# A change to a kernel

A Trainium2 kernel in Tile. Each change is traced through the code before it is run; then its result is given, and at the end why.

## The kernel

This version passes the check below.

~~~python
from contextlib import ExitStack
import concourse.bass as bass
import concourse.tile as tile
from concourse import mybir
from concourse.bass import ds, ts
from concourse._compat import with_exitstack
F32 = mybir.dt.float32
I32 = mybir.dt.int32
AF = mybir.ActivationFunctionType
ALU = mybir.AluOpType
PSUM = bass.MemoryType.PSUM
P = 128
D = 64
EPS = 1e-8
CH = 512
S = 32
CD = 2 * CH
ROWS = 16
LAG = 10
XR = 8
TURNED = 2
ITEMS = 4
IDX = 3
PERIOD = 4
BY_SP = ((0, 0), (0, 3), (0, 6), (1, 3), (1, 6), (2, 3), (2, 6), (3, 0), (3, 3))
BY_ACT = ((0, 1), (0, 4), (1, 1), (1, 4), (1, 7), (2, 1), (2, 7), (3, 1), (3, 4))
GROUP = 32
AHEAD = 7
SLOTS = 5
LISTS = 4
SIDES = (0, 1, 3, 4, 6, 7)
ROW = 4 * D
U8 = mybir.dt.uint8
@with_exitstack
def din_kernel(
    ctx: ExitStack,
    tc: tile.TileContext,
    r_user: bass.AP,
    r_hist: bass.AP,
    r_item: bass.AP,
    r_cate: bass.AP,
    u_emb: bass.AP,
    i_emb: bass.AP,
    c_emb: bass.AP,
    au_W1: bass.AP,
    au_b1: bass.AP,
    au_alpha: bass.AP,
    au_W2: bass.AP,
    au_b2: bass.AP,
    W1: bass.AP,
    b1: bass.AP,
    alpha1: bass.AP,
    W2: bass.AP,
    b2: bass.AP,
    alpha2: bass.AP,
    W3: bass.AP,
    b3: bass.AP,
    out: bass.AP,
):
    nc = tc.nc
    L, B = r_hist.shape
    NT = B // P
    TD = 2 * CD // P
    ND = NT // TD
    V = i_emb.shape[0]
    A = au_W1.shape[1]
    Z1, Z2, ZO = W1.shape[1], W2.shape[1], W3.shape[1]
    ZA = P // 2
    ZB = Z1 - ZA
    STATS = nc.vector.BN_STATS_DIM
    const = ctx.enter_context(tc.tile_pool(name="const", bufs=1))
    small = ctx.enter_context(tc.tile_pool(name="small", bufs=2))
    psum = ctx.enter_context(tc.tile_pool(name="psum", bufs=1, space=PSUM))
    dram = ctx.enter_context(tc.tile_pool(name="dram", bufs=1, space=bass.MemoryType.DRAM))
    def make(name, *shape, dt=F32):
        return const.tile(list(shape), dt, name=name)
    def col(v):
        return v.rearrange("(p o) -> p o", o=1)
    def quarter(e, g, n=S):
        return slice((2 * e + g) * S, (2 * e + g) * S + n)
    px = [psum.tile([P, CD], F32, name=f"px{i}") for i in range(2)]
    pg = psum.tile([P, CD], F32, name="pg")
    py = psum.tile([P, CD], F32, name="py")
    rows = [make(f"rows{i}", P, TD, D) for i in range(ROWS)]
    hT = [make(f"hT{i}", P, CD) for i in range(TURNED)]
    xs = [make(f"xs{i}", P, CD) for i in range(XR)]
    itT = [make(f"itT{i}", P, CD) for i in range(ITEMS)]
    items = [dram.tile([P, CD], F32, name=f"items{c}") for c in range(ND)]
    cates = [dram.tile([P, CD], F32, name=f"cates{c}") for c in range(ND)]
    cur = [make(f"cur{c}", P, CD) for c in range(ND)]
    hm = make("hm", P, CD)
    total = py[:, :S]
    part = make("part", P, S)
    w = pg[:, :TD]
    itp = [make(f"itp{c}", P, CD) for c in range(ND)]
    uT, cT = itp[4:8], itp[:4]
    idx = [make(f"idx{i}", P, NT, dt=I32) for i in range(IDX)]
    ids = [idx[(i - 1) % IDX if i == 0 else (L + i - 1) % IDX] for i in range(2)]
    lists = make("lists", P, len(SIDES) * P, dt=I32)
    stats = [make(f"st{i}", P, 2 * ND, STATS) for i in range(3)]
    cate_ids = make("cate_ids", P, TD, dt=I32)
    rstds = [make(f"rs{i}", P, 1) for i in range(3)]
    shifts = [make(f"sh{i}", P, 1) for i in range(3)]
    def gather(dst, ids, n, table):
        nc.gpsimd.indirect_dma_start(
            out=dst[:, n, :],
            out_offset=None,
            in_=table,
            in_offset=bass.IndirectOffsetOnAxis(ap=ids, axis=0),
        )
    def load_ids(t, v):
        nc.sync.dma_start(t, v.rearrange("(p n) -> p n", n=NT))
    def load_hist_ids(i, l):
        load_ids(idx[i], r_hist[l])
    def by_tile(t, i):
        return t[:, ts(i, CH)].rearrange("p (n t) -> p n t", t=S)
    def transpose(dst, of, n0=0, n1=TD):
        for i in range(2):
            for e in range(2):
                nc.vector.transpose(by_tile(dst[ts(e, D)], i)[:, n0:n1], of[ts(i, D), n0:n1, ts(e, S)])
    def layer(dst, pairs, first=True, last=True):
        for i in range(2):
            for j, (lhsT, rhs) in enumerate(pairs):
                nc.tensor.matmul(
                    dst[:, ts(i, CH)], lhsT, rhs[:, ts(i, CH)],
                    start=(first and j == 0), stop=(last and j == len(pairs) - 1),
                    skip_group_check=not (first and last),
                )
    def root(dst, var):
        n, w = var.shape
        v = small.tile([P, 2], F32, tag="v", name="v")[:n, :w]
        t = small.tile([P, 2], F32, tag="t", name="t")[:n, :w]
        nc.vector.tensor_single_scalar(v, var, EPS, ALU.add)
        nc.vector.tensor_single_scalar(t.bitcast(I32), v.bitcast(I32), 1, ALU.logical_shift_right)
        nc.vector.tensor_scalar(dst.bitcast(I32), t.bitcast(I32), -1.0, float(0x5F3759DF), ALU.mult, ALU.add)
        for _ in range(4):
            nc.vector.tensor_mul(t, dst, dst)
            nc.vector.scalar_tensor_tensor(t, t, -0.5, v, ALU.mult, ALU.mult)
            nc.vector.scalar_tensor_tensor(dst, t, 1.5, dst, ALU.add, ALU.mult)
    blk_h = make("blk_h", P, P)
    blk_i = rows[-1][:, :2].rearrange("p n d -> p (n d)")
    blk_m = make("blk_m", P, P)
    au_w = rows[-2].rearrange("p n d -> p (n d)")[:, : 4 * A].rearrange("p (f a) -> p f a", f=4)
    au_bias = make("au_bias", P, 1)
    au_al = make("au_al", P, 1)
    au_1al = make("au_1al", P, 1)
    au_w2 = make("au_w2", P, 1)
    au_bias2 = make("au_bias2", P, 1)
    halves = [(0, S), (S, A - S)]
    PAST = A - S
    extra = make("extra", P, 1)
    others = make("others", P, 1)
    open_ = make("open", P, 1)
    place_of = rows[-1].rearrange("p n d -> p (n d)")[:, P : P + 1].bitcast(I32)
    slopes, over, made = (
        rows[-1].rearrange("p n d -> p (n d)")[:, i * P : i * P + n].rearrange("p (f a) -> p f a", a=A)
        for i, n in ((2, A), (3, A), (4, 5 * A))
    )
    def attention_weights():
        for t in (blk_h, blk_i, blk_m, au_bias, au_al, au_w2):
            nc.vector.memset(t, 0.0)
        nc.sync.dma_start(au_bias2, au_b2.partition_broadcast(P))
        nc.sync.dma_start(slopes, au_alpha.partition_broadcast(P))
        nc.sync.dma_start(over, au_W2.rearrange("a o -> (a o)").partition_broadcast(P))
        for e in range(2):
            w = au_W1.rearrange("(g d) a -> d g a", d=D)[e * S : (e + 1) * S]
            for g in range(2):
                r = quarter(e, g)
                nc.sync.dma_start(au_w[r], w)
                for q, (a0, n) in enumerate(halves):
                    c, a = quarter(q, g, n), slice(a0, a0 + n)
                    nc.vector.tensor_add(blk_h[r, c], au_w[r, 0, a], au_w[r, 2, a])
                    nc.vector.tensor_sub(blk_i[r, c], au_w[r, 1, a], au_w[r, 2, a])
                    nc.vector.tensor_copy(blk_m[r, c], au_w[r, 3, a])
        for g in range(2):
            for q, (a0, n) in enumerate(halves):
                r, a = quarter(q, g, n), slice(a0, a0 + n)
                nc.sync.dma_start(au_bias[r], col(au_b1)[a])
                nc.sync.dma_start(au_al[r], col(au_alpha)[a])
                nc.sync.dma_start(au_w2[r], au_W2[a])
        nc.vector.tensor_scalar(au_1al, au_al, -1.0, 1.0, ALU.mult, ALU.add)
        nc.vector.tensor_mul(au_1al, au_1al, au_w2)
    def extra_unit():
        nc.vector.tensor_single_scalar(place_of, place_of, P - 1 - S, ALU.bitwise_and)
        nc.vector.tensor_copy(extra, place_of)
        nc.vector.tensor_single_scalar(extra, extra, float(2 * S + PAST), ALU.is_equal)
        nc.vector.tensor_scalar(others, extra, -1.0, 1.0, ALU.mult, ALU.add)
        nc.vector.tensor_scalar_mul(open_, extra, 100.0)
        nc.vector.tensor_mul(slopes, slopes, over)
        nc.vector.tensor_mul(made[:, :4], au_w, slopes.to_broadcast([P, 4, A]))
        nc.sync.dma_start(over, au_b1.partition_broadcast(P))
        nc.vector.tensor_mul(made[:, 4:], slopes, over)
        sums = small.tile([P, 5], F32, tag="sums", name="sums")
        nc.vector.reduce_sum(sums, made, axis=mybir.AxisListType.X)
        for e in range(2):
            for g in range(2):
                r = quarter(e, g)
                c = slice((2 + g) * S + PAST, (2 + g) * S + PAST + 1)
                nc.vector.tensor_add(blk_h[r, c], sums[r, 0:1], sums[r, 2:3])
                nc.vector.tensor_sub(blk_i[r, c], sums[r, 1:2], sums[r, 2:3])
                nc.vector.tensor_copy(blk_m[r, c], sums[r, 3:4])
        nc.vector.scalar_tensor_tensor(au_bias, extra, sums[:, 4:5], au_bias, ALU.mult, ALU.add)
        nc.vector.tensor_add(au_1al, au_1al, extra)
    w1a = make("w1a", P, 4, P)
    w1b = make("w1b", P, 4, S)
    w2a = make("w2a", P, P)
    w2b = make("w2b", P, 4, P)
    w3 = make("w3", P, 2 * ZO)
    b1a = make("b1a", P, 1)
    b1b = make("b1b", S, 1)
    bias2 = make("bias2", P, 1)
    bias3 = make("bias3", P, ZO)
    ala, alb, al2 = make("ala", P, 1), make("alb", P, 1), make("al2", P, 1)
    al1a, al1b, al12 = make("al1a", P, 1), make("al1b", P, 1), make("al12", P, 1)
    same_a = make("same_a", P, P)
    same_b = make("same_b", P, P)
    rank = rows[-2].rearrange("p n d -> p (n d)")[:, 7 * P + 16 : 7 * P + 24].bitcast(I32)
    lanes, lane = (rows[-2].rearrange("p n d -> p (n d)")[:, (5 + i) * P : (6 + i) * P].bitcast(I32) for i in range(2))
    def head_weights():
        for t in (w1a, w1b, w2a, w2b, w3, bias2, al2):
            nc.vector.memset(t, 0.0)
        w1 = W1.rearrange("(f d) z -> d f z", d=D)
        for e in range(2):
            for g in range(2):
                r, d = quarter(e, g), ts(e, S)
                nc.sync.dma_start(w1a[r, :, ts(g, ZA)], w1[d, :, :ZA])
                nc.sync.dma_start(w1b[r, :, ts(g, ZB)], w1[d, :, ZA:])
        for g in range(2):
            nc.sync.dma_start(w2a[ts(g, ZA), g * ZA : g * ZA + Z2], W2[:ZA])
            nc.sync.dma_start(b1a[ts(g, ZA)], col(b1)[:ZA])
            nc.sync.dma_start(ala[ts(g, ZA)], col(alpha1)[:ZA])
            nc.sync.dma_start(b1b[ts(g, ZB)], col(b1)[ZA:])
            nc.sync.dma_start(bias2[g * ZA : g * ZA + Z2], col(b2))
            nc.sync.dma_start(al2[g * ZA : g * ZA + Z2], col(alpha2))
            nc.sync.dma_start(w3[g * ZA : g * ZA + Z2, ts(g, ZO)], W3)
            for j in range(4):
                r = slice(j * S + g * ZB, j * S + (g + 1) * ZB)
                nc.sync.dma_start(w2b[r, j, g * ZA : g * ZA + Z2], W2[ZA:])
                nc.sync.dma_start(alb[r], col(alpha1)[ZA:])
        nc.sync.dma_start(bias3, b3.partition_broadcast(P))
    def head_numbers():
        for t, u in ((ala, al1a), (alb, al1b), (al2, al12)):
            nc.vector.tensor_scalar(u, t, -1.0, 1.0, ALU.mult, ALU.add)
        for t, n in ((same_a, ZA), (same_b, ZB)):
            nc.vector.tensor_single_scalar(lane, lanes, n - 1, ALU.bitwise_and)
            nc.vector.tensor_copy(t, lane)
            nc.vector.tensor_scalar(t, t, 0.0, n / P, ALU.is_equal, ALU.mult)
    flat = i_emb.rearrange("v d -> (v d)").bitcast(U8)
    def list_of(l):
        r = l % LISTS * S
        return lists[r : r + 1]
    def load_list(l):
        of = list_of(l).rearrange("o (s p) -> o s p", p=P)
        v = r_hist[ds(l, 1)].rearrange("l (p c n) -> l c p n", c=ND, n=TD)[:, :, :, TD - 1]
        for s in range(0, len(SIDES), 2):
            nc.sync.dma_start(of[:, s : s + 2], v[:, SIDES[s] : SIDES[s] + 2])
    def scale_list(l):
        nc.vector.tensor_scalar_mul(list_of(l), list_of(l), ROW)
    class Queue:
        def __init__(self, name, engine, queue, tiles):
            self.name, self.engine, self.queue, self.tiles = name, engine, queue, tiles
            self.slots = [make(f"{name}_rows{i}", P, D) for i in range(SLOTS)]
            self.landed = [tc.alloc_semaphore(f"{name}_landed{i}") for i in range(SLOTS)]
            self.total = L * len(tiles) // PERIOD
            self.rate = P * len(tiles) / (PERIOD * ND)
            self.done = 0
            self.at = None
        def tile(self, l, c):
            p, t = divmod(l, PERIOD)
            return p * len(self.tiles) + self.tiles.index((t, c)) if (t, c) in self.tiles else None
        def until(self, k):
            return min(self.total * P, max(0, int((k + AHEAD) * self.rate)))
        def pump(self, upto):
            while self.done < upto:
                m, r = divmod(self.done, P)
                if r % GROUP == 0:
                    p, t = divmod(m, len(self.tiles))
                    l, c = self.tiles[t]
                    j = SIDES.index(c) * P + r
                    _, self.at = nc.values_load_multi_w_load_instructions(
                        list_of(p * PERIOD + l)[:, j : j + GROUP],
                        engines=(self.engine,), min_val=0, max_val=ROW * (V - 1),
                        skip_runtime_bounds_check_because="the DMA checks the address against the table",
                    )
                row = flat[ds(self.at[r % GROUP], ROW)].rearrange("(o d) -> o d", o=1)
                dst = self.slots[m % SLOTS].bitcast(U8)[r : r + 1]
                dma = self.queue.dma_start(dst, row).then_inc(self.landed[m % SLOTS], 16)
                tc.no_tile_sem_insts.add(dma.ins.name)
                tc.add_to_no_dep_group(f"{self.name}{m}", dma.ins)
                self.done += 1
        def take(self, m):
            fence = self.queue.wait_ge(self.landed[m % SLOTS], 16 * P)
            tc.declare_fence(fence.ins, group=f"{self.name}{m}")
            self.queue.sem_clear(self.landed[m % SLOTS])
            return self.slots[m % SLOTS]
    by_sync = Queue("sp", mybir.EngineType.SP, nc.sync, BY_SP)
    by_scalar = Queue("act", mybir.EngineType.Activation, nc.scalar, BY_ACT)
    queues = (by_sync, by_scalar)
    def side(k):
        for q in queues:
            m = q.tile(*divmod(k, ND))
            if m is not None:
                return q, m
    def fetch(k):
        l, c = divmod(k, ND)
        for n in range(TD - (side(k) is not None)):
            j = c * TD + n
            gather(rows[k % ROWS], idx[l % IDX][:, j : j + 1], n, i_emb)
    def place(k, taken):
        if taken is not None:
            nc.scalar.copy(rows[k % ROWS][:, TD - 1], taken)
    def gate(k, between):
        i = k // ND % 3
        nc.scalar.activation(pg, xs[k % XR], AF.Sigmoid, bias=shifts[i], scale=rstds[i])
        between()
    def weights(k):
        nc.vector.scalar_tensor_tensor(py, pg, au_1al, xs[k % XR], ALU.mult, ALU.mult)
        nc.vector.transpose(pg, py)
        nc.vector.reduce_sum(total, pg.rearrange("p (n a) -> p n a", a=S), axis=mybir.AxisListType.X)
        nc.vector.tensor_copy(part[P // 2 :], total[P // 2 :])
        for i in range(2):
            for g in range(2):
                nc.vector.scalar_tensor_tensor(
                    w[quarter(i, g)],
                    total[quarter(0, g), ts(i, TD)], au_bias2[quarter(0, g)], part[quarter(1, g), ts(i, TD)],
                    ALU.add, ALU.add,
                )
    def weigh(k):
        of = py.rearrange("p (n d) -> p n d", d=D)
        if k < ND:
            of = cur[k].rearrange("p (n d) -> p n d", d=D)
        nc.vector.tensor_mul(of, rows[k % ROWS], w.unsqueeze(2).to_broadcast([P, TD, D]))
        if k >= ND:
            nc.vector.tensor_add(cur[k % ND], py, cur[k % ND])
    def hidden(k):
        nc.vector.tensor_add(xs[k % XR], px[k % 2], itp[k % ND])
    def measure(k):
        l, c = divmod(k, ND)
        for i in range(2):
            nc.vector.bn_stats(stats[l % 3][:, 2 * c + i, :], xs[k % XR][:, ts(i, CH)])
    def turn(k):
        transpose(hT[k % TURNED], rows[k % ROWS])
        nc.scalar.copy(py, hT[k % TURNED])
    def load_items(k):
        nc.sync.dma_start(itT[k % ITEMS], items[k % ND])
    def product(k):
        layer(px[k % 2], [(blk_h, hT[k % TURNED])], last=False)
        nc.vector.tensor_mul(hm, py, itT[k % ITEMS])
        layer(px[k % 2], [(blk_m, hm)], first=False)
    def moments(l):
        i = l % 3
        mv = small.tile([P, 2], F32, tag="mv", name="mv")
        nc.vector.bn_aggr(mv, stats[i].rearrange("p c s -> p (c s)"))
        other = small.tile([P, 2], F32, tag="other", name="other")
        for q in range(2):
            for g in range(2):
                nc.vector.tensor_copy(other[quarter(q, g)], mv[quarter(q, 1 - g)])
        total = small.tile([P, 2], F32, tag="total", name="total")
        nc.vector.tensor_add(total, mv, other)
        mean = small.tile([P, 1], F32, tag="mean", name="mean")
        nc.vector.tensor_scalar_mul(mean, total[:, 0:1], 0.5)
        dev = small.tile([P, 1], F32, tag="dev", name="dev")
        nc.vector.tensor_sub(dev, mv[:, 0:1], mean)
        half = small.tile([P, 1], F32, tag="half", name="half")
        nc.vector.tensor_scalar_mul(half, total[:, 1:2], 0.5)
        var = small.tile([P, 1], F32, tag="var", name="var")
        nc.vector.scalar_tensor_tensor(var, dev, dev, half, ALU.mult, ALU.add)
        root(rstds[i], var)
        nc.vector.tensor_mul(rstds[i], rstds[i], others)
        nc.vector.scalar_tensor_tensor(shifts[i], mean, -1.0, rstds[i], ALU.mult, ALU.mult)
        nc.vector.tensor_add(shifts[i], shifts[i], open_)
    K = L * ND
    def step(k):
        def has(j):
            return 0 <= j < K
        def some(n):
            by_scalar.pump(min(by_scalar.done + n, by_scalar.until(k + 1)))
        if has(k + 2):
            load_items(k + 2)
        if has(k):
            l, c = divmod(k, ND)
            if c == 0 and l + 2 < L:
                load_hist_ids((l + 2) % IDX, l + 2)
            if c == 0 and l + 2 == L:
                load_ids(ids[1], r_user)
            if c == 1 and l + 2 < L:
                load_list(l + 2)
            fetch(k)
            q, m = side(k) or (None, None)
            taken = q and q.take(m)
        by_sync.pump(by_sync.until(k + 1))
        norm = has(k - 3) and (k - 3) % ND == ND - 1
        if has(k - LAG) and not norm:
            gate(k - LAG, lambda: some(5))
        if has(k):
            place(k, taken)
        if has(k - 1):
            turn(k - 1)
        if has(k - 3):
            hidden(k - 3)
            measure(k - 3)
        if norm:
            moments((k - 3) // ND)
            some(20)
            if has(k - LAG):
                gate(k - LAG, lambda: some(5))
        by_scalar.pump(by_scalar.until(k + 1))
        if has(k - 1):
            product(k - 1)
        if has(k - LAG):
            weights(k - LAG)
            weigh(k - LAG)
        if has(k) and k % ND == ND - 2 and k // ND + 2 < L:
            scale_list(k // ND + 2)
    NK = -(-c_emb.shape[0] // P)
    flat_tile = lambda t: t.rearrange("p n d -> p (n d)")
    numbers = cur[0][: 2 * ND]
    chosen = [cur[1 + i][: 2 * ND].rearrange("r (j m) -> r j m", m=P) for i in range(2)]
    equal = [t[:, ts(h, CH)] for t in (*cur[3:5], hm) for h in range(2)]
    spread = [cur[5 + i].rearrange("p (k g m) -> p k g m", g=2, m=P) for i in range(2)]
    of_row = flat_tile(rows[14])[:, 7 * P : 7 * P + NK]
    turns_of_equal = iter(range(10**6))
    def category_numbers():
        raw = numbers.bitcast(I32)
        for i in range(2):
            nc.sync.dma_start(
                raw[i * ND : (i + 1) * ND].rearrange("c (p n) -> c p n", n=TD),
                r_cate.rearrange("(p c n) -> c p n", c=ND, n=TD)[:, ts(i, D)],
            )
        for t in spread:
            nc.vector.memset(t, 0.0)
        for k in range(NK):
            n = min(P, c_emb.shape[0] - k * P)
            for g in range(2):
                nc.sync.dma_start(
                    spread[k // 4][:n, k % 4, g].rearrange("p (e h d) -> p e h d", e=2, h=2)[:, :, g],
                    c_emb[k * P : k * P + n].rearrange("p (e d) -> p e d", e=2),
                )
        nc.scalar.copy(numbers, raw)
        for j in range(2 * ND):
            nc.vector.tensor_scalar(
                chosen[j // ND][:, j % ND],
                lanes[: 2 * ND, j : j + 1].to_broadcast([2 * ND, P]), float(P), None, ALU.is_equal,
            )
        nc.vector.tensor_copy(of_row, rank)
    def category(c, i):
        to = py[:, ts(i, CH)]
        r = i * ND + c
        for g in range(2):
            said = pg[:, ts(g, CH)]
            nc.tensor.matmul(
                said.rearrange("p (n t) -> p n t", t=S), chosen[r // ND][:, r % ND],
                numbers.rearrange("r (g t n) -> r g n t", g=2, n=TD)[:, g],
                start=True, stop=True,
            )
            for k in range(NK):
                ones = equal[next(turns_of_equal) % len(equal)]
                nc.vector.tensor_scalar(ones, said, of_row[:, k : k + 1], None, ALU.is_equal)
                nc.tensor.matmul(
                    to, spread[k // 4][:, k % 4, g], ones,
                    start=(g == 0 and k == 0), stop=(g == 1 and k == NK - 1),
                )
        nc.scalar.copy(xs[c % XR][:, ts(i, CH)], to)
    def before(k):
        for q in queues:
            q.pump(q.until(k + 1))
    with tc.manual_schedule():
        load_ids(ids[0], r_item)
        for l in range(min(2, L)):
            load_hist_ids(l, l)
            load_list(l)
        nc.sync.dma_start(cate_ids, r_cate.rearrange("(p n) -> p n", n=NT)[:, (ND - 1) * TD :])
        nc.gpsimd.iota(lanes, pattern=[[1, P]], base=P, channel_multiplier=-1)
        nc.gpsimd.iota(rank, pattern=[[P, NK]], base=0, channel_multiplier=1)
        nc.gpsimd.iota(place_of, pattern=[[1, 1]], base=0, channel_multiplier=1)
        category_numbers()
        attention_weights()
        extra_unit()
        for l in range(min(2, L)):
            scale_list(l)
        head_weights()
        halves_of = [(c, i) for c in range(ND - 1) for i in range(2)]
        for c in range(ND + 1):
            if c < ND:
                for n in range(TD):
                    j = c * TD + n
                    gather(rows[c], ids[0][:, j : j + 1], n, i_emb)
            else:
                for n in range(TD):
                    gather(rows[c], cate_ids[:, n : n + 1], n, c_emb)
            if c:
                it = itT[(c - 1) % ITEMS]
                transpose(it, rows[c - 1])
                nc.sync.dma_start(items[c - 1], it)
                layer(px[c % 2], [(blk_i, it)])
                nc.scalar.activation(itp[c - 1], px[c % 2], AF.Identity, bias=au_bias)
            if c < ND:
                category(*halves_of.pop(0))
            before(c - ND - 1)
        for k in range(2):
            load_items(k)
        head_numbers()
        for k, half in enumerate(halves_of):
            category(*half)
            before(k - 1)
        transpose(xs[ND - 1], rows[ND])
        for c in range(ND):
            nc.sync.dma_start(cates[c], xs[c % XR])
        for q in queues:
            assert q.done <= SLOTS * P
    za = [xs[(K - XR + c) % XR] for c in range(ND)]
    spare = [rows[(K + j) % ROWS] for j in range(ROWS)]
    flat_rows = [flat_tile(t) for t in spare]
    zb = flat_rows[4:6]
    res = [
        flat_rows[3][:, i * 4 * TD * ZO : (i + 1) * 4 * TD * ZO].rearrange("p (i n o) -> p i n o", i=4, n=TD)
        for i in range(2)
    ]
    pz = [px[K % 2], px[(K + 1) % 2], pg, py]
    zst = [make(f"zst{i}", P, n, STATS) for i, n in enumerate((2 * ND, 4, 2 * ND))]
    def measure_head(i, j, t):
        for h in range(2):
            nc.vector.bn_stats(zst[i][:, 2 * j + h, :], t[:, ts(h, CH)])
    def head_fetch(c):
        for n in range(TD):
            i = c * TD + n
            gather(spare[c % 4], ids[1][:, i : i + 1], n, u_emb)
    LATE = 12
    def head_layer(pairs, first, last):
        layer(pz[1][:S], [(w1b[:, f], t) for f, t in pairs], first=first, last=last)
        layer(pz[0], [(w1a[:, f], t) for f, t in pairs], first=first, last=last)
    def head_known(c):
        head_layer(((2, cT[c % 4]), (1, itT[(K + c) % ITEMS])), True, False)
    def head_sums(c):
        transpose(hT[c % TURNED], cur[c].rearrange("p (n d) -> p n d", d=D))
        head_layer(((3, hT[c % TURNED]),), False, False)
    def head_users(c):
        for n0, n1 in ((0, LATE), (LATE, TD)) if c == ND - 1 else ((0, TD),):
            transpose(uT[c % 4], spare[c % 4], n0, n1)
        head_layer(((0, uT[c % 4]),), False, True)
        nc.scalar.activation(zb[c // 4][ts(c % 4, S)], pz[1][:S], AF.Identity, bias=b1b)
        nc.scalar.activation(za[c], pz[0], AF.Identity, bias=b1a)
    def head_measure(c):
        if c % 4 == 3:
            measure_head(1, c // 4, zb[c // 4])
        measure_head(0, c, za[c])
    def head_load(c):
        head_fetch(c)
        nc.sync.dma_start(cT[c % 4], cates[c])
        load_items(K + c)
    with tc.manual_schedule():
        for k in range(K):
            step(k)
        first_weighed = LAG - ND
        for c in range(first_weighed + 1):
            head_load(c)
            step(K + c)
        head_known(0)
        for c in range(ND):
            k = K - ND + c
            if c:
                weights(k)
                weigh(k)
            if c + 1 < ND:
                gate(k + 1, lambda: None)
            if c + first_weighed + 1 < ND:
                head_load(c + first_weighed + 1)
            if c:
                head_measure(c - 1)
            head_sums(c)
            head_users(c)
            if c + 1 < ND:
                head_known(c + 1)
        head_measure(ND - 1)
        def head_moments(parts):
            n = len(parts)
            mv = small.tile([P, n, 2], F32, tag=f"hmv{n}", name="hmv")
            for j, (i, _) in enumerate(parts):
                nc.vector.bn_aggr(mv[:, j], zst[i].rearrange("p c s -> p (c s)"))
            for j, (_, same) in enumerate(parts):
                nc.tensor.matmul(pg[:, j : j + 1], same, mv[:, j, 0:1], start=True, stop=True)
            mean = small.tile([P, n], F32, tag=f"hmean{n}", name="hmean")
            nc.vector.tensor_copy(mean, pg[:, :n])
            dev = small.tile([P, n], F32, tag=f"hdev{n}", name="hdev")
            nc.vector.tensor_sub(dev, mv[:, :, 0], mean)
            nc.vector.tensor_mul(dev, dev, dev)
            nc.vector.tensor_add(dev, dev, mv[:, :, 1])
            for j, (_, same) in enumerate(parts):
                nc.tensor.matmul(py[:, j : j + 1], same, dev[:, j : j + 1], start=True, stop=True)
            rstd = small.tile([P, n], F32, tag=f"hrstd{n}", name="hrstd")
            root(rstd, py[:, :n])
            shift = small.tile([P, n], F32, tag=f"hshift{n}", name="hshift")
            nc.vector.scalar_tensor_tensor(shift, mean, -1.0, rstd, ALU.mult, ALU.mult)
            return [(rstd[:, j : j + 1], shift[:, j : j + 1]) for j in range(n)]
        temps = [hm, *flat_rows[6:8]]
        turns = iter(range(1000))
        def dice(dst, z, norm, al1, al):
            p = temps[next(turns) % len(temps)]
            nc.scalar.activation(p, z, AF.Sigmoid, bias=norm[1], scale=norm[0])
            nc.vector.tensor_scalar(p, p, al1, al, ALU.mult, ALU.add)
            nc.vector.tensor_mul(dst, p, z)
        z2 = flat_rows[8:]
        na, nb = head_moments([(0, same_a), (1, same_b)])
        ab = uT[:2]
        def second(c):
            nc.scalar.activation(z2[c], pz[c % 4], AF.Identity, bias=bias2)
            measure_head(2, c, z2[c])
        def first(c):
            dice(cur[c], za[c], na, al1a, ala)
            if c % 4 == 0:
                dice(ab[c // 4], zb[c // 4], nb, al1b, alb)
        first(0)
        for c in range(ND):
            if c + 1 < ND:
                first(c + 1)
            for h in range(2):
                cols = ts(h, CH)
                nc.tensor.matmul(pz[c % 4][:, cols], w2a, cur[c][:, cols], start=True, stop=False)
                nc.tensor.matmul(pz[c % 4][:, cols], w2b[:, c % 4], ab[c // 4][:, cols], start=False, stop=True)
            if c:
                second(c - 1)
        second(ND - 1)
        (n2,) = head_moments([(2, same_a)])
        def answer(g):
            nc.vector.transpose(xs[(K - 1 - g) % XR], pz[2 * g])
            r = xs[(K - 1 - g) % XR].rearrange("p (i n m) -> p i n m", i=2, m=S)
            for i in range(2):
                nc.vector.tensor_add(
                    res[g][:, 2 * i : 2 * i + 2],
                    r[:, i, :, : 2 * ZO].rearrange("p n (g o) -> p g n o", o=ZO),
                    bias3.unsqueeze(1).unsqueeze(1).to_broadcast([P, 2, TD, ZO]),
                )
            for q in range(4):
                (nc.sync, nc.scalar)[q % 2].dma_start(
                    out.rearrange("(b t n) o -> t b n o", t=S, n=NT)[:, :, ts(4 * g + q, TD)],
                    res[g][ts(q, S)],
                )
        for c in range(ND):
            g, q = divmod(c, 4)
            dice(cur[c], z2[c], n2, al12, al2)
            layer(pz[2 * g][q * S : q * S + 2 * ZO], [(w3, cur[c])])
        for g in range(2):
            answer(g)
_INS = ["r_user", "r_hist", "r_item", "r_cate"] + [
    "L0_rec_" + n
    for n in (
        "u_emb i_emb c_emb au_W1 au_b1 au_alpha au_W2 au_b2 W1 b1 alpha1 W2 b2 alpha2 W3 b3".split()
    )
]
def kernel(**inputs):
    import numpy as np
    from concourse import bacc
    from concourse.bass_utils import run_bass_kernel_spmd
    nc = bacc.Bacc("TRN2", target_bir_lowering=False, num_devices=1)
    arrays, args = {}, []
    for name in _INS:
        a = np.ascontiguousarray(inputs[name])
        arrays[f"in_{name}"] = a
        args.append(
            nc.dram_tensor(f"in_{name}", a.shape, mybir.dt.from_np(a.dtype), kind="ExternalInput").ap()
        )
    shape = (inputs["r_user"].shape[0], inputs["L0_rec_W3"].shape[1])
    args.append(nc.dram_tensor("out_0", shape, F32, kind="ExternalOutput").ap())
    with tile.TileContext(nc) as tc:
        din_kernel(tc, *args)
    r = run_bass_kernel_spmd(nc, [arrays], core_ids=[0])
    return r.results[0]["out_0"]
~~~

## The check

Each version is built for the chip and then run in the instruction-level simulator with its race detector on. The run must end, and the outputs must be finite and agree with the reference within bounds. A version can fail by a data race, a semaphore race, a deadlock, NaN or inf, wrong values, a read of memory that it has not written, or a refusal by the build. The simulator fills memory that was never written with NaN and refuses most reads of bytes that still belong to an earlier tile. Tile gives a tile its slot at its first write; tiles of one tag take their slots in the order in which the code first writes them, while other ready work may be reordered; a deadlock over slots is found when the kernel is built. The race detector takes semaphore waits and drains, with what follows from them, as order. Queue order serves between TensorE's matmuls and transposes, except in the row-tile case below; on another engine it does not order a compute instruction's write after an earlier compute instruction's read, whatever the distance. It also counts as data races, when nothing orders them, two engines on one PSUM bank and 32-partition quadrant, reads included; two matmuls from different row tiles of one tiling mode into one bank and quadrant; and two Pool instructions in which different Q7 cores both read or both write the same 16 partitions, the cores being counted from each operand's start partition. A wait on an engine's compute instruction covers its earlier compute instructions. Most reads of SBUF or PSUM bytes last written under another tensor's name are refused, padding included.

## Change 1, to the kernel above

~~~diff
--- before.py
+++ after.py
@@ -21,14 +21,13 @@
 TURNED = 2
 ITEMS = 4
 IDX = 3
-PERIOD = 4
-BY_SP = ((0, 0), (0, 3), (0, 6), (1, 3), (1, 6), (2, 3), (2, 6), (3, 0), (3, 3))
-BY_ACT = ((0, 1), (0, 4), (1, 1), (1, 4), (1, 7), (2, 1), (2, 7), (3, 1), (3, 4))
+PERIOD = 2
+BY_SP = ((1, 7),)
 GROUP = 32
-AHEAD = 7
-SLOTS = 5
+AHEAD = 8
+SLOTS = 3
 LISTS = 4
-SIDES = (0, 1, 3, 4, 6, 7)
+SIDES = (7,)
 ROW = 4 * D
 U8 = mybir.dt.uint8
 @with_exitstack
@@ -137,6 +136,7 @@
             nc.vector.tensor_mul(t, dst, dst)
             nc.vector.scalar_tensor_tensor(t, t, -0.5, v, ALU.mult, ALU.mult)
             nc.vector.scalar_tensor_tensor(dst, t, 1.5, dst, ALU.add, ALU.mult)
+    same = make("same", P, P)
     blk_h = make("blk_h", P, P)
     blk_i = rows[-1][:, :2].rearrange("p n d -> p (n d)")
     blk_m = make("blk_m", P, P)
@@ -250,12 +250,14 @@
         r = l % LISTS * S
         return lists[r : r + 1]
     def load_list(l):
-        of = list_of(l).rearrange("o (s p) -> o s p", p=P)
-        v = r_hist[ds(l, 1)].rearrange("l (p c n) -> l c p n", c=ND, n=TD)[:, :, :, TD - 1]
-        for s in range(0, len(SIDES), 2):
-            nc.sync.dma_start(of[:, s : s + 2], v[:, SIDES[s] : SIDES[s] + 2])
+        if any(t == l % PERIOD for t, _ in BY_SP):
+            of = list_of(l).rearrange("o (s p) -> o s p", p=P)
+            v = r_hist[ds(l, 1)].rearrange("l (p c n) -> l c p n", c=ND, n=TD)[:, :, :, TD - 1]
+            for s, c in enumerate(SIDES):
+                nc.sync.dma_start(of[:, s : s + 1], v[:, c : c + 1])
     def scale_list(l):
-        nc.vector.tensor_scalar_mul(list_of(l), list_of(l), ROW)
+        if any(t == l % PERIOD for t, _ in BY_SP):
+            nc.vector.tensor_scalar_mul(list_of(l), list_of(l), ROW)
     class Queue:
         def __init__(self, name, engine, queue, tiles):
             self.name, self.engine, self.queue, self.tiles = name, engine, queue, tiles
@@ -294,8 +296,7 @@
             self.queue.sem_clear(self.landed[m % SLOTS])
             return self.slots[m % SLOTS]
     by_sync = Queue("sp", mybir.EngineType.SP, nc.sync, BY_SP)
-    by_scalar = Queue("act", mybir.EngineType.Activation, nc.scalar, BY_ACT)
-    queues = (by_sync, by_scalar)
+    queues = (by_sync,)
     def side(k):
         for q in queues:
             m = q.tile(*divmod(k, ND))
@@ -309,10 +310,9 @@
     def place(k, taken):
         if taken is not None:
             nc.scalar.copy(rows[k % ROWS][:, TD - 1], taken)
-    def gate(k, between):
+    def gate(k):
         i = k // ND % 3
         nc.scalar.activation(pg, xs[k % XR], AF.Sigmoid, bias=shifts[i], scale=rstds[i])
-        between()
     def weights(k):
         nc.vector.scalar_tensor_tensor(py, pg, au_1al, xs[k % XR], ALU.mult, ALU.mult)
         nc.vector.transpose(pg, py)
@@ -340,7 +340,7 @@
             nc.vector.bn_stats(stats[l % 3][:, 2 * c + i, :], xs[k % XR][:, ts(i, CH)])
     def turn(k):
         transpose(hT[k % TURNED], rows[k % ROWS])
-        nc.scalar.copy(py, hT[k % TURNED])
+        layer(py, [(same, hT[k % TURNED])])
     def load_items(k):
         nc.sync.dma_start(itT[k % ITEMS], items[k % ND])
     def product(k):
@@ -373,15 +373,13 @@
     def step(k):
         def has(j):
             return 0 <= j < K
-        def some(n):
-            by_scalar.pump(min(by_scalar.done + n, by_scalar.until(k + 1)))
-        if has(k + 2):
-            load_items(k + 2)
+        if has(k + 1):
+            load_items(k + 1)
         if has(k):
             l, c = divmod(k, ND)
-            if c == 0 and l + 2 < L:
+            if c == 4 and l + 2 < L:
                 load_hist_ids((l + 2) % IDX, l + 2)
-            if c == 0 and l + 2 == L:
+            if c == 4 and l + 2 == L:
                 load_ids(ids[1], r_user)
             if c == 1 and l + 2 < L:
                 load_list(l + 2)
@@ -391,7 +389,7 @@
         by_sync.pump(by_sync.until(k + 1))
         norm = has(k - 3) and (k - 3) % ND == ND - 1
         if has(k - LAG) and not norm:
-            gate(k - LAG, lambda: some(5))
+            gate(k - LAG)
         if has(k):
             place(k, taken)
         if has(k - 1):
@@ -401,10 +399,8 @@
             measure(k - 3)
         if norm:
             moments((k - 3) // ND)
-            some(20)
             if has(k - LAG):
-                gate(k - LAG, lambda: some(5))
-        by_scalar.pump(by_scalar.until(k + 1))
+                gate(k - LAG)
         if has(k - 1):
             product(k - 1)
         if has(k - LAG):
@@ -443,6 +439,7 @@
                 lanes[: 2 * ND, j : j + 1].to_broadcast([2 * ND, P]), float(P), None, ALU.is_equal,
             )
         nc.vector.tensor_copy(of_row, rank)
+        nc.vector.tensor_single_scalar(same, lanes, float(P), ALU.is_equal)
     def category(c, i):
         to = py[:, ts(i, CH)]
         r = i * ND + c
@@ -497,8 +494,7 @@
             if c < ND:
                 category(*halves_of.pop(0))
             before(c - ND - 1)
-        for k in range(2):
-            load_items(k)
+        load_items(0)
         head_numbers()
         for k, half in enumerate(halves_of):
             category(*half)
@@ -562,7 +558,7 @@
                 weights(k)
                 weigh(k)
             if c + 1 < ND:
-                gate(k + 1, lambda: None)
+                gate(k + 1)
             if c + first_weighed + 1 < ND:
                 head_load(c + first_weighed + 1)
             if c:
~~~

### Trace

1. The diff, hunk by hunk.
- Constants: `PERIOD` 4 to 2, one queue tile `BY_SP = ((1, 7),)`, `AHEAD` 7 to 8, `SLOTS` 5 to 3, `SIDES = (7,)`. These touch `lists` (now [128, 128] I32), `sp_rows0..2`, the `sp_landed0..2` semaphores, and the last gather column of some tiles.
- New const tile `same`, [128, 128] F32.
- `load_list` and `scale_list` act only for lists with `l % 2 == 1`, with one DMA of one [1, 1, 128] piece.
- The ACT queue is gone, with its slots, semaphores and pumps (`some`, `between`).
- `gate` loses its callback.
- `turn` fills `py` (PSUM) by TensorE with `same` in place of the ScalarE copy.
- `step`: items load one step ahead instead of two, and `load_hist_ids` and `load_ids(ids[1], ...)` move from `c == 0` to `c == 4`. `load_list(l + 2)` stays at `c == 1`.
- `category_numbers` writes `same` from `lanes`.
- The preamble loads items only for k = 0.
- The tail calls `gate(k + 1)`.

2. Dimensions. `TD = 2 * 1024 // 128` = 16. `uT = itp[4:8]`, the old side number 7 and `r_cate...[:, ts(i, D)]` fit ND = 8 (B = 16384). L is not printed. The old totals `L * 9 // 4` must cover every tile that is taken, which holds only where L is a multiple of 4. With PERIOD 2, the total is L/2 tiles, exactly the number of odd lists.

3. Space. The five `act_rows` slots and two `sp_rows` slots free 7 × 256 B per partition. `lists` falls from 3072 B to 512 B, and `same` adds 512 B. The sum shrinks, so no space refusal follows.

4. `same`: is it written before its first read, and is it an identity? `iota(lanes, pattern=[[1, P]], base=P, channel_multiplier=-1)` gives 128 + j - p, and `is_equal` with 128.0 gives 1 at j = p. It is written in `category_numbers()`, before any `turn`. The I32 input with an F32 output has the same form as `chosen`. `lanes` is a view of `rows[-2]`, columns 640 to 767, and is live at that point. `au_w` takes columns 0 to 4A of the same buffer, and `lanes` was already read from there by `head_numbers` in the base code. This closes.

5. `turn` now runs `layer(py, [(same, hT)])`: two matmuls of 512 columns, one bank each, each with start and stop set. `product` then reads `py` once on VectorE against `itT` in SBUF, so one PSUM input. The engine change brings a TensorE write after VectorE reads of `py` in `weigh(k - LAG)` of the step before. Both are tracked tile accesses, and no semaphore exclusion applies to them. The operand is legal: SBUF stationary and moving, PSUM output.

6. Items. Step k loads `itT[(k + 1) % 4]`, and `product(k)` runs in step k + 1. The preamble supplies k = 0 and step 0 supplies k = 1. The last step with `has(k + 1)` is K - 2, loading K - 1, read in step K. `head_load(c)` loads K + c as before. Each read has its write.

7. History ids. List l + 2 lands in `idx[(l + 2) % 3]`, the slot of list l - 1, whose last gather was at step 8l - 1. The load is now at step 8l + 4, and the first use is at 8l + 16. `ids[1] = idx[L % 3]` is loaded at l = L - 2, c = 4, and the last list in that slot, L - 3, is finished. This closes.

8. Queue rate. `rate = 128 * 1 / (2 * 8)` = 8 rows per step, and `until(k) = (k + 8) * 8`. In the preamble, `before(-1)` gives until(0) = 64, and the six remaining halves end with `before(4)`, until(5) = 104. The assert limit is 3 × 128 = 384, so it holds.

9. Is tile m complete when taken? It is taken at step 16m + 15. The step before pumped to until(16m + 15) = 128m + 184, above 128(m + 1). The semaphore reaches 128 × 16 = 2048, which meets `wait_ge(..., 16 * P)`. Tile 0 is taken at step 15, when 184 rows are issued.

10. Slot reuse. Rows of tile m + 3 start when (k + 9) × 8 > 128m + 384, that is k ≥ 16m + 40. The clear was at 16m + 15 and the `place` copy in the same step. No increment of the next user falls before the clear.

11. Does each list exist when the pump reads its ids? The reader is `list_of(p * PERIOD + l)[:, j : j + GROUP]` at `r % GROUP == 0`. Tile m uses p = m, l = 1, so list 2m + 1. The first read comes when done = 128m and the pump goes beyond it.
- m = 0: list 1, row 32. The preamble runs `load_list(1)` and `scale_list(1)` before the first non-zero pump. Good.
- m = 1: list 3, row 3 × 32 = 96. Step 7 pumps to until(8) = 128. Step 8 pumps to until(9) = 136, so done = 128 gives m = 1, r = 0, and the instruction loads `lists[96:97, 0:32]` into SP registers.
- The writer of row 96 is `load_list(l + 2)` under `if c == 1 and l + 2 < L` with l = 1, so step 9. `scale_list(3)` runs at `k % ND == ND - 2`, so step 14.

12. Could an earlier write cover row 96? The preamble loop `range(min(2, L))` touches lists 0 and 1. List 0 is now skipped by the `any(...)` test, and list 1 is row 32. Step 1 calls `load_list(2)`, which is also skipped. `lists` is its own const tile with no memset and no alias. Row 96 is therefore never written when step 8 reads it. Dependency tracking cannot help, since the load follows the read in code order and is at most held behind it.

13. A comparison with the old numbers resolves why the same placing worked. There, until(k) = (k + 7) × 36 and period p starts at row 1152p, so the first read is at step 32p - 7, with the load at 32p - 15 and the scale at 32p - 10. Now the read is at 16m - 8, the load at 16m - 7 and the scale at 16m - 2, so both come late.

14. Later trips. For m = 1, row 160 is reached at step 12, after the load but before the scale, so unscaled ids would give wrong byte addresses. For m = 3, list 7 would read the scaled ids of list 3. Those are wrong values, but they come after the first fault.

15. Weighing. Steps 3 to 10 find no refusal, race or hang. The list read at step 8 is certain on every schedule: 32 ids from memory still in its never-written state, which would also serve as out-of-range addresses into `flat`. Wrong values from unscaled or stale lists rank behind it. The forecast is a read of unwritten memory.

Verdict before the run: it reads memory that it has not written, or goes out of bounds (chance of passing: 3 in 100).

### Result

The version read memory that it had not written, or went out of bounds.

~~~text
RuntimeError: Attempt to read data for sbuf tensor lists_137 (id: 57) accessed memory that's uninitialized
~~~

## Trying a fix

Steps 11 and 12 found this fault: `lists_137` is the tile `lists`, and its uninitialized bytes are row 96, read at step 8. A repair must load and scale list 2m + 1 before step 16m - 8; one list earlier does both and keeps `AHEAD = 8`.

~~~diff
--- before.py
+++ after.py
@@ -382,6 +382,6 @@
             if c == 4 and l + 2 == L:
                 load_ids(ids[1], r_user)
-            if c == 1 and l + 2 < L:
-                load_list(l + 2)
+            if c == 1 and l + 3 < L:
+                load_list(l + 3)
             fetch(k)
             q, m = side(k) or (None, None)
@@ -407,6 +407,6 @@
             weights(k - LAG)
             weigh(k - LAG)
-        if has(k) and k % ND == ND - 2 and k // ND + 2 < L:
-            scale_list(k // ND + 2)
+        if has(k) and k % ND == ND - 2 and k // ND + 3 < L:
+            scale_list(k // ND + 3)
     NK = -(-c_emb.shape[0] // P)
     flat_tile = lambda t: t.rearrange("p n d -> p (n d)")
~~~

List 2m + 1 now loads at step 16m - 15 and is scaled at 16m - 10, before its first read at 16m - 8. The preamble supplies list 1, and list 2 is never used. Row reuse is safe: the last read is at 16m + 4, the next load at 16m + 17. Space is unchanged. The remaining risk is a hidden fault in the new `py` matmuls or queue, which looks small. Chance of passing: 88 in 100.

The patched version passed the check.

The pass confirms the two hunks together; neither ran alone, and the patched version was not run on a chip. The patch cures the fault and keeps the lead of 8; each list row is only filled one list sooner. "A repair must load and scale list 2m + 1 before step 16m - 8" is false as a must: a shorter lead would move the read instead. `range(min(2, L))` suffices only while list 2 is skipped.

## Why change 1 failed

Ids that are read into registers must be loaded and scaled by instructions that come earlier in the code; Tile can only hold a later write behind the read. Here `until` and `rate` fix when a list is first read, while `step` fixes when it is filled. Before the change the first read of a period's first list came 8 steps after its load and 3 after its scaling; the closest case was list 4p + 1 on the ACT queue, first read at step 32p, 7 steps after its load and 2 after its scaling. By the code, a chip would be harmed: it would form row addresses from leftover bytes, with the runtime bounds check skipped.

The trace in hindsight. The forecast was right. Steps 11 and 12 decided it, and the arithmetic of step 13 is correct, though it shows the earlier rate safe only for the first list of each period.

Step 2 states a condition on L, whose value is not printed, but the verdict does not rest on it. The further faults that step 14 lists, unscaled ids from row 160 at step 12 and list 3's ids read for list 7, are absent from the patched version, where every read follows its own list's scaling. Its pass also settles, for the checker, the doubts on `same`, `py` in `turn`, items and history ids.

To carry over. When a change alters the rate, period, tile order or lead of a prefetch queue, or the steps that fill its index lists, recompute the step at which each tile's first index is read, and compare it with the steps that load and scale that index list.
